# A change to a kernel

A Trainium2 kernel in raw Bass. Each change is traced through the code before it is run; then its result is given, and at the end why.

## The inputs

The reference program's inputs, by name, type and shape:

~~~text
L0_attn_x: float32 [4, 256, 256]
L0_attn_W_qkvz: float32 [12288, 256]
L0_attn_W_ba: float32 [64, 256]
L0_attn_conv_w: float32 [8192, 4]
L0_attn_dt_bias: float32 [32]
L0_attn_A_log: float32 [32]
L0_attn_norm_w: float32 [128]
L0_attn_W_out: float32 [256, 4096]
L0_ffn_sw1: float32 [2, 256, 176]
L0_ffn_sb1: float32 [2, 176]
L0_ffn_sw2: float32 [2, 176, 256]
L0_ffn_sb2: float32 [2, 256]
L0_ffn_rw1: float32 [32, 256, 176]
L0_ffn_rb1: float32 [32, 176]
L0_ffn_rw2: float32 [32, 176, 256]
L0_ffn_rb2: float32 [32, 256]
L0_ffn_router_w: float32 [256, 32]
L0_ffn_router_b: float32 [32]
~~~

## The kernel

This version passes the check below. Parts that the changes do not touch are left out, as marked.

~~~python
from contextlib import ExitStack
import numpy as np
import concourse.bass as bass
from concourse import mybir
F32 = mybir.dt.float32
F16 = mybir.dt.float16
U8 = mybir.dt.uint8
ALU = mybir.AluOpType
ACT = mybir.ActivationFunctionType
AX = mybir.AxisListType.X
P = 128
B, S, D = 4, 256, 256
TOK = B * S
NT = TOK // P
KT = D // P
HQK, HV, HD = 16, 32, 128
GW = 6 * HD
NLEV = 7
NE, NSH, DH = 34, 2, 176
TOPK = 6
NPAD = 8 - TOPK
MH = DH // 2
# ... lines 23 to 29 left out
def shape_constants():
# ... lines 31 to 39 left out
    lev = np.zeros((P, 10, P), np.float32)
# ... lines 41 to 46 left out
def build(nc, x, wqkvz, wba, convw, dtb, alog, normw, wout, w1, b1, w2, b2, rw, rb, c32, eye16, lev, out):
    ctx = ExitStack()
    with ctx:
        def sb(name, shape, dt=F32):
            return ctx.enter_context(nc.sbuf_tensor(name, shape, dt))
        def sem(name):
            return ctx.enter_context(nc.semaphore(name))
        bank = [ctx.enter_context(nc.psum_tensor(f"bank{i}", [P, 512], F32)) for i in range(8)]
        FB = bank[0:2]
        KQ_BANK, KB_BANK = bank[2], bank[3]
        X_BANK, WT_BANK = bank[4], bank[5]
        Y_BANK, R_BANK = bank[6], bank[7]
        cst = sb("cst", [P, 6, P])
        ident, strict, upper, below, ones = (cst[:, n, :] for n in range(5))
        mask2 = cst[:, 1:3, :]
        eye = sb("eye", [P, 4, P], F16)
# ... lines 63 to 80 left out
        wo = sb("wo", [P, 2, 2, D])
# ... lines 82 to 85 left out
        sq = sb("sq", [P, 2, TOK])
# ... lines 87 to 91 left out
        gm = sb("gm", [P, 2, 2, 2, P])
        ex = sb("ex", [P, 2, 2, 2, P])
# ... lines 94 to 100 left out
        l16 = sb("l16", [P, 2, 4, P], F16)
        t16 = sb("t16", [P, 2, 4, P], F16)
        u16 = sb("u16", [P, 2, 4, P], F16)
        x16 = sb("x16", [P, 2, 4, P], F16)
        u32 = sb("u32", [P, 2, 4, P])
        y0 = sb("y0", [P, 2, P])
# ... lines 107 to 128 left out
        s_const, s_w, s_wload, s_mconst, s_out = map(sem, ("s_const", "s_w", "s_wload", "s_mconst", "s_out"))
        s_w2load = sem("s_w2load")
        s_wload2 = sem("s_wload2")
        s_wload_odd = sem("s_wload_odd")
        s_ln, s_lna, s_tp, s_tpe, s_ba, s_gd, s_ga, s_gp = map(
            sem, ("s_ln", "s_lna", "s_tp", "s_tpe", "s_ba", "s_gd", "s_ga", "s_gp"))
        s_levm = sem("s_levm")
        s_apart = {e: sem(f"s_apart{n}") for n, e in enumerate((nc.vector.engine, nc.scalar.engine, nc.gpsimd.engine))}
        s_fill, s_empty, s_conv, s_silu, s_sq, s_rs, s_kq, s_sc, s_wos = map(
            sem, ("s_fill", "s_empty", "s_conv", "s_silu", "s_sq", "s_rs", "s_kq", "s_sc", "s_wos"))
        s_gm, s_kk, s_arg, s_mask, s_cross, s_exp, s_at, s_nt, s_l16, s_a32, s_tu = map(
            sem, ("s_gm", "s_kk", "s_arg", "s_mask", "s_cross", "s_exp", "s_at", "s_nt", "s_l16", "s_a32", "s_tu"))
        s_x, s_xev, s_wm, s_wtm, s_tup, s_uup, s_u32 = map(
            sem, ("s_x", "s_xev", "s_wm", "s_wtm", "s_tup", "s_uup", "s_u32"))
        s_y, s_y0, s_a, s_r, s_vn, s_p, s_r1, s_o, s_hsq, s_hz, s_ss, s_ln2, s_rr, s_ht, s_op, s_acc = map(
            sem, ("s_y", "s_y0", "s_a", "s_r", "s_vn", "s_p", "s_r1", "s_o", "s_hsq", "s_hz", "s_ss", "s_ln2",
                  "s_rr", "s_ht", "s_op", "s_acc"))
        s_mh, s_mr, s_mo, s_ma = map(sem, ("s_mh", "s_mr", "s_mo", "s_ma"))
        block = ctx.enter_context(nc.Block())
        def grp(gg, off, per, n):
            v = per * off + n
            return v if gg is None else gg * (2 * per) + v
        def wait_g(eng, s, G, per, n):
            gg, off = G
            if gg is None and per * off + n <= 0:
                return
            eng.wait_ge(s, grp(gg, off, per, n))
        def wait_u(eng, s, U, per, n):
            (gg, off), b = U
            wait_g(eng, s, (gg, off), 4 * per, per * b + n)
        def apart(eng):
            eng.sem_inc(s_apart[eng.engine], 1)
        def before(G, k):
            return (G[0], G[1] - k)
        def wait_e(eng, s, ee, p, per, n):
            v = per * p + n
            if isinstance(ee, int):
                if 2 * per * ee + v > 0:
                    eng.wait_ge(s, 2 * per * ee + v)
            else:
                eng.wait_ge(s, ee * (2 * per) + v)
        def experts(eng, expert):
            expert(0, 0)
            expert(0, 1)
# ... lines 173 to 222 stand in the diff
            return G[1] if G[0] is None else G[0] * 2 + G[1]
        @block.sync
        def _(sp):
            sp.dma_start(xs[:], x.rearrange("(t p) d -> p t d", p=P)).then_inc(s_const, 16)
            sp.dma_start(cst[:], c32).then_inc(s_const, 16)
            sp.dma_start(eye[:], eye16).then_inc(s_const, 16)
            sp.dma_start(sq[:].rearrange("p k t -> p (k t)")[:, 0:10 * P], lev.rearrange("p k i -> p (k i)")).then_inc(s_const, 16)
            sp.dma_start(wba_sb[:], wba.rearrange("(k p) n -> p k n", p=P)).then_inc(s_const, 16)
            sp.dma_start(dtb_sb[:], dtb.partition_broadcast(P)).then_inc(s_const, 16)
            sp.dma_start(alog_sb[:], alog.partition_broadcast(P)).then_inc(s_const, 16)
            sp.dma_start(nw_sb[:], normw).then_inc(s_const, 16)
            def load_group(F):
                q = F[1] % 2
                f = group_index(F)
                s = s_w if q == 0 else s_wload_odd
                wait_g(sp, s_fill, before(F, 2), FILLS, RANK[11] + 1)
                sp.dma_start(wt[:, q], wqkvz[:, :, bass.ds(f, 1), :].rearrange("p k o n -> p k (o n)")
                             ).then_inc(s, 16)
                wait_g(sp, s_conv, before(F, 2), 16, 16)
                sp.dma_start(cw[:, q], convw[:, bass.ds(f, 1)].rearrange("p o k c -> p (o k) c")).then_inc(s, 16)
                wait_g(sp, s_op, before(F, 2), 4, 4)
                sp.dma_start(wo[:, q], wout[:, bass.ds(f, 1)].rearrange("p o v n -> p (o v) n")).then_inc(s, 16)
            load_group((None, 0))
            load_group((None, 1))
            with sp.Fori(1, HQK // 2) as gg:
                load_group((gg, 0))
                load_group((gg, 1))
            sp.dma_start(b1s[:], b1).then_inc(s_mconst, 16)
            sp.dma_start(b2s[:], b2).then_inc(s_mconst, 16)
            sp.dma_start(rws[:], rw.rearrange("(k p) n -> p k n", p=P)).then_inc(s_mconst, 16)
            sp.dma_start(rbs[:], rb.partition_broadcast(P)).then_inc(s_mconst, 16)
            def load_expert(ee, p):
                s = (s_wload, s_wload2)[p]
                e = ee * 2 + p
                wait_e(sp, s_mo, ee, p, 4, -4)
                sp.dma_start(w1s[:, p], w1[bass.ds(e, 1)].rearrange("o (k p) n -> p (o k) n", p=P)).then_inc(s, 16)
                sp.dma_start(w2s[:, p], w2[bass.ds(e, 1)].rearrange("o (k p) n -> p (o k) n", p=MH)).then_inc(s, 16)
            sp.wait_ge(s_conv, 16 * HQK)
            experts(sp, load_expert)
            sp.wait_ge(s_gd, GD_OUT)
            sp.dma_start(out.rearrange("(t p) d -> p t d", p=P), acc[:]).then_inc(s_out, 16)
            sp.wait_ge(s_out, 16)
        def wait_weights(eng, F):
            gg, off = F
            s = s_w if off % 2 == 0 else s_wload_odd
            n = 48 * (off // 2 + 1)
            eng.wait_ge(s, n if gg is None else gg * 48 + n)
        @block.tensor
        def _(pe):
            pe.wait_ge(s_const, 128)
            def transpose_tokens(first, ready, ready_value):
                for n in range(4):
                    k, half = n // 2, n % 2
                    pe.wait_ge(ready, ready_value)
                    if n >= 2:
                        pe.wait_ge(s_tpe, first + n - 1)
                    for m in range(4):
                        mm = nc.tensor.transpose(FB[n % 2][:, m * P:(m + 1) * P],
                                                 xn[:, 4 * half + m, k * P:(k + 1) * P], ident)
                    mm.then_inc(s_tp, 1)
            transpose_tokens(0, s_gd, GD_LN1)
            pe.wait_ge(s_tpe, 4)
            for t in range(NT):
                for k in range(KT):
                    mm = nc.tensor.matmul(bank[2][:, t * 64:(t + 1) * 64], xnT[:, k, t * P:(t + 1) * P],
                                          wba_sb[:, k, :], start=(k == 0), stop=(k == KT - 1))
            mm.then_inc(s_ba, 1)
            pe.wait_ge(s_gd, GD_G)
            nc.tensor.matmul(bank[3][:, 0:256], upper, scal[:, C_G].rearrange("p h t -> p (h t)"), start=True, stop=True).then_inc(s_ba, 1)
            nc.tensor.matmul(bank[4][:, 0:256], below, scal[:, C_G].rearrange("p h t -> p (h t)"), start=True, stop=True).then_inc(s_ba, 1)
            pe.wait_ge(s_gd, GD_SCAL)
            def fill(F, n):
# ... lines 295 to 298 left out
                if n < 12:
# ... lines 300 to 303 left out
                    for k in range(KT):
                        mm = nc.tensor.matmul(dst[:, :], wt[:, q, k, col:col + HD],
                                              xnT[:, k, half * 512:(half + 1) * 512],
                                              start=(k == 0), stop=(k == KT - 1))
                elif n < 16:
                    wait_g(pe, s_sq, F, 2, (n - 12) // 2 + 1)
                    half = n % 2
                    mm = nc.tensor.matmul(dst[:, :], ones, sq[:, (n - 12) // 2, half * 512:(half + 1) * 512],
                                          start=True, stop=True)
                else:
                    wait_g(pe, s_silu, F, 2, 1)
                    for m in range(4):
# ... lines 316 to 323 stand in the diff
                nc.tensor.matmul(KQ_BANK[:, :], kq[:, q, b, 0, 0:P], kqf, start=True, stop=True).then_inc(s_kk, 1)
                wait_u(pe, s_gm, U, 1, 1)
# ... lines 326 to 344 stand in the diff
                        o, r = X_BANK[:, m * P:(m + 1) * P], T[:, m]
                    elif n == 5:
                        o = X_BANK[:, m * 64:(m + 1) * 64]
                        r = T[:, m].rearrange("p (a h c) -> p a h c", a=2, h=2)[:, :, 0]
                    else:
# ... lines 350 to 355 stand in the diff
                    for m in range(4):
                        if n < 5:
                            o, r = X_BANK[:, m * P:(m + 1) * P], X[:, m]
                        else:
                            o = X_BANK[:, m * 64:(m + 1) * 64]
                            r = X[:, m].rearrange("p (a h c) -> p a h c", a=2, h=2)[:, :, 0]
                        mm = nc.tensor.matmul(o, Ut[:, m], r, start=True, stop=True)
                    mm.then_inc(s_wm, 1)
                for m in range(4):
                    if n < 5:
                        o, l, r = WT_BANK[:, m * P:(m + 1) * P], X[:, m], Ut[:, m]
                    elif n == 5:
                        o, l = WT_BANK[:, m * 64:(m + 1) * 64], X[:, m]
                        r = Ut[:, m].rearrange("p (a h c) -> p a h c", a=2, h=2)[:, :, 1]
                    else:
# ... lines 371 to 377 stand in the diff
                    wait_g(pe, s_empty, G, FILLS, FILLS)
                    wait_u(pe, s_ln2, (G, b - 1), 1, 1)
                else:
                    wait_u(pe, s_r1, U, 2, 2)
                    wait_u(pe, s_vn, U, 6, 4)
                for v in range(2):
                    rhs = vtok[:, q, 2 * b, v] if c == 0 else r1[:, v]
# ... lines 385 to 390 stand in the diff
                    wait_u(pe, s_acc, (G, b - 1), 1, 1)
                for v in range(2):
# ... lines 393 to 398 stand in the diff
                                          start=False, stop=True, skip_group_check=True)
                mm.then_inc(s_y, 1)
            def p(U, _):
# ... lines 402 to 405 left out
            def o(U, k):
                (G, b), w, q = U, U[1] % 2, U[0][1] % 2
                if k == 0:
                    wait_u(pe, s_vn, U, 6, 6)
                    wait_u(pe, s_at, U, 2, 2)
                    for v in range(2):
                        for c in range(2):
                            dst = R_BANK[:, (2 * v + c) * P:(2 * v + c + 1) * P]
                            mm = nc.tensor.matmul(dst, vn[:, v, c], at[:, w, v, c], start=(v == 0 and c == 0),
                                                  stop=(c == 0), skip_group_check=True)
                            if c == 1:
# ... lines 417 to 422 stand in the diff
                    wait_u(pe, s_ht, U, 1, 1)
                    wait_g(pe, s_wos, G, 1, 1)
                    for c in range(2):
                        for v in range(2):
                            mm = nc.tensor.matmul(R_BANK[:, c * D:(c + 1) * D], hT[:, v, c], wo[:, q, v],
# ... lines 428 to 434 stand in the diff
            for t in range(NT):
                for k in range(KT):
                    mm = nc.tensor.matmul(bank[2][:, t * 32:(t + 1) * 32], xnT[:, k, t * P:(t + 1) * P],
                                          rws[:, k, :], start=(k == 0), stop=(k == KT - 1))
            mm.then_inc(s_ba, 1)
            pe.wait_ge(s_gd, GD_GATES)
            for half in range(2):
                for m in range(4):
                    t = 4 * half + m
                    mm = nc.tensor.transpose(FB[half][0:NE, m * P:(m + 1) * P], gates[:, t], ident)
                mm.then_inc(s_tp, 1)
            pe.wait_ge(s_tpe, 10)
            for t in range(NT):
                mm = nc.tensor.matmul(bank[4 + t // 2][:, (t % 2) * D:(t % 2 + 1) * D], gT[:, t * P:(t + 1) * P],
                                      b2s[:, :], start=True, stop=True)
            mm.then_inc(s_ba, 1)
            pe.wait_ge(s_gd, GD_MOE0)
            def expert(ee, p):
                s = (s_wload, s_wload2)[p]
                pe.wait_ge(s, ee * 32 + 32)
                for half in range(2):
                    for m in range(2):
                        n = 2 * half + m
                        wait_e(pe, s_mr, ee, p, 4, n - 3)
                        for k in range(KT):
                            mm = nc.tensor.matmul(bank[n][0:MH, :], w1s[:, p, k, m * MH:(m + 1) * MH],
                                                  xnT[:, k, half * 512:(half + 1) * 512],
                                                  start=(k == 0), stop=(k == KT - 1))
                        mm.then_inc(s_mh, 1)
                for i in range(4):
                    wait_e(pe, s_mr, ee, p, 4, 2 if i < 2 else 4)
                    wait_e(pe, s_ma, ee, p, 8, 2 * i - 6)
                    for t in (2 * i, 2 * i + 1):
                        for k in range(2):
                            mm = nc.tensor.matmul(bank[4 + i][:, (t % 2) * D:(t % 2 + 1) * D],
                                                  hid[:, p, k, t * P:(t + 1) * P], w2s[:, p, k, :],
                                                  start=(k == 0), stop=(k == 1))
                    mm.then_inc(s_mo, 1)
            experts(pe, expert)
# ... lines 474 to 479 stand in the diff
                nc.scalar.activation(lnv[:, :], mv[:, :, 1], ACT.Ln, bias=bias[:, 0:1]).then_inc(s_lna, 1)
                act.wait_ge(s_lna, count)
                nc.scalar.activation(rstd[:, :], lnv[:, :], ACT.Exp, scale=-0.5).then_inc(s_lna, 1)
            def copy_transposed(first):
                for n in range(4):
                    k, half = n // 2, n % 2
                    act.wait_ge(s_tp, first + n + 1)
# ... lines 487 to 491 left out
            nc.scalar.activation(za[:], ba[:, :, 0], ACT.Exp, scale=-1.0).then_inc(s_ga, 1)
            nc.scalar.activation(alog_sb[:], alog_sb[:], ACT.Exp).then_inc(s_ga, 1)
            act.wait_ge(s_gd, GD_ABS)
            nc.scalar.activation(zc[:], zc[:], ACT.Exp, scale=-1.0).then_inc(s_ga, 1)
# ... lines 496 to 499 left out
            nc.scalar.activation(za[:].rearrange("p t h -> p (t h)"), bank[3][:, 0:256], ACT.Exp).then_inc(s_ga, 1)
            nc.scalar.activation(zb[:].rearrange("p t h -> p (t h)"), bank[4][:, 0:256], ACT.Exp).then_inc(s_ga, 1)
            def fill(F, n):
# ... lines 503 to 507 left out
                if n < 8:
                    i = n // 2
                    wait_g(act, s_conv, before(F, 1), 16, 4 * i + 4)
                    ins = nc.scalar.copy(xpad[:, i, 2 * half:2 * half + 2, 3:S + 3],
                                         src[:, :].rearrange("p (b s) -> p b s", b=2))
                elif n < 12:
                    wait_g(act, s_hz, before(F, 2), 4, 4)
                    ins = nc.scalar.activation(zs[:, q, (n - 8) // 2, half * 512:(half + 1) * 512], src[:, :],
                                               ACT.Silu)
                elif n < 16:
                    i = (n - 12) // 2
                    wait_g(act, s_kq, before(F, 1), 2, i + 1)
                    ins = nc.scalar.activation(rs[:, i, half * 512:(half + 1) * 512], src[:, :], ACT.Ln,
                                               bias=bias[:, 1:2])
                else:
                    wait_g(act, s_r, before(F, 2), 8, 8)
# ... lines 524 to 529 stand in the diff
                wait_g(act, s_conv, F, 16, 16)
                nc.scalar.activation(sil[:, 2:4], sil[:, 2:4], ACT.Silu).then_inc(s_silu, 1)
            def norm(F, _):
# ... lines 533 to 541 stand in the diff
                nc.scalar.copy(cross[:, w], KQ_BANK[:, :].rearrange("p (k c i) -> p k c i", k=2, c=2)[:, :, 1]
                               ).then_inc(s_cross, 1)
# ... lines 544 to 557 stand in the diff
                else:
                    wait_u(act, s_wtm, U, 6, n - 1)
                if n < 5:
                    ins = nc.scalar.copy(x16[:, w].rearrange("p m c -> p (m c)"), X_BANK[:, :])
                elif n == 5:
                    ins = nc.scalar.copy(x16[:, w].rearrange("p m (a h c) -> p (m a) h c", a=2, h=2)[:, :, 0],
                                         X_BANK[:, 0:256].rearrange("p (m c) -> p m c", c=32))
# ... lines 565 to 578 stand in the diff
                for v in range(2):
                    nc.scalar.mul(vn[:, v, c], Y_BANK[:, v * P:(v + 1) * P], sc[:, q, C_BETA, v, 2 * b + c:2 * b + c + 1]
                                  ).then_inc(s_vn, 1)
                if c == 0:
                    for v in range(2):
                        nc.scalar.mul(v0s[:, v], Y_BANK[:, v * P:(v + 1) * P], sc[:, q, C_ELB, v, 2 * b:2 * b + 1]
                                      ).then_inc(s_vn, 1)
            def o(U, k):
# ... lines 587 to 592 stand in the diff
                                         ).then_inc(s_ln2, 1)
# ... lines 594 to 600 stand in the diff
            act.wait_ge(s_gd, GD_LMAX)
            nc.scalar.activation(lg[:, :, 2:34], lg[:, :, 2:34], ACT.Exp).then_inc(s_ga, 1)
# ... lines 603 to 606 left out
            def expert(ee, p):
                for half in range(2):
                    for m in range(2):
# ... lines 610 to 614 left out
                        nc.scalar.activation(hid[:, p, m, half * 512:(half + 1) * 512], bank[n][0:MH, :], ACT.Relu,
                                             bias=b1s[:, bass.ds(ee * 2 + p, 1), m].rearrange("p o -> p (o)")
# ... lines 617 to 620 left out
        def _(dve):
# ... lines 622 to 641 left out
            nc.vector.tensor_copy(levm[:].rearrange("p k i -> p (k i)"),
                                  sq[:].rearrange("p k t -> p (k t)")[:, 0:10 * P]).then_inc(s_levm, 1)
            dve.wait_ge(s_levm, 1)
# ... lines 645 to 677 left out
            def conv(F, i):
                q = F[1] % 2
                wait_g(dve, s_empty, F, FILLS, RANK[2 * i + 1] + 1)
                if i == 0:
                    wait_weights(dve, F)
                    wait_g(dve, s_fill, before(F, 1), FILLS, FILLS)
                if i == 2:
                    wait_g(dve, s_kq, before(F, 1), 2, 2)
                    wait_g(dve, s_sq, before(F, 1), 2, 2)
                dst = sil[:, i].rearrange("p (b s) -> p b s", b=B)
# ... lines 688 to 694 left out
            def norm(F, _):
                q, f = F[1] % 2, group_index(F)
                wait_g(dve, s_vn, before(F, 2), 24, 24)
                nc.vector.tensor_copy(sc[:, q], scal[:, :, bass.ds(f * 2, 2), :]).then_inc(s_sc, 1)
                wait_g(dve, s_kk, before(F, 2), 8, 8)
                for i in range(2):
# ... lines 701 to 709 stand in the diff
                nc.vector.tensor_tensor(kqm[:, w, 0], KQ_BANK[:, :].rearrange("p (k c i) -> p k c i", k=2, c=2)[:, :, 0],
                                        mask2, ALU.mult).then_inc(s_mask, 1)
# ... lines 712 to 717 stand in the diff
                wait_g(dve, s_sc, G, 1, 1)
                for v in range(2):
                    for c in range(2):
                        nc.vector.scalar_tensor_tensor(
                            out=nt[:, w, v, c], in0=kqm[:, w, c, 0], scalar=sc[:, q, C_BETA, v, 2 * b + c:2 * b + c + 1],
                            in1=ex[:, w, v, c], op0=ALU.mult, op1=ALU.mult).then_inc(s_nt, 1)
                wait_u(dve, s_nt, U, 4, 4)
                wait_u(dve, s_x, prev2, 6, 6)
# ... lines 726 to 732 stand in the diff
                quad = lambda a: a.rearrange("p (m c) -> p m c", m=4)
                wait_u(dve, s_wm, U, 6, n + 1) if n < 6 else None
                if n == 0:
                    wait_u(dve, s_tu, U, 2, 2)
                    wait_u(dve, s_l16, U, 1, 1)
                else:
                    wait_u(dve, s_tup, U, 6, n)
                    wait_u(dve, s_uup, U, 7, n)
                if n < 5:
                    apart(dve)
                    nc.vector.copy_predicated(T, by4(2 * n), quad(X_BANK[:, :])).then_inc(s_tup, 1)
                    if n == 0:
                        src = l16[:, w]
                    else:
                        src = quad(WT_BANK[:, :])
                        wait_u(dve, s_wtm, U, 6, n)
                    apart(dve)
                    nc.vector.copy_predicated(Ut, by4(2 * n + 1), src).then_inc(s_uup, 1)
                elif n == 5:
                    new = X_BANK[:, 0:256].rearrange("p (m a c) -> p m a c", m=4, a=2)
                    nc.vector.tensor_copy(T[32:64, :, 0:32], new[32:64, :, 0])
                    nc.vector.tensor_copy(T[96:128, :, 64:96], new[96:128, :, 1]).then_inc(s_tup, 1)
                    wait_u(dve, s_wtm, U, 6, n)
                    new = WT_BANK[:, 0:256].rearrange("p (m a c) -> p m a c", m=4, a=2)
                    nc.vector.tensor_copy(Ut[0:32, :, 32:64], new[0:32, :, 0])
                    nc.vector.tensor_copy(Ut[64:96, :, 96:128], new[64:96, :, 1]).then_inc(s_uup, 1)
# ... lines 759 to 765 stand in the diff
                    wait_u(dve, s_y, (G, b - 1), 4, 4)
                else:
                    wait_u(dve, s_y, U, 4, 2)
                    wait_u(dve, s_r1, U, 2, 2)
                src = vtok[:, q, 2 * b] if c == 0 else r1[:]
                nc.vector.tensor_tensor(rr[:], src, R_BANK[:, 0:256].rearrange("p (v d) -> p v d", v=2),
                                        ALU.subtract).then_inc(s_r, 1)
            def p(U, _):
# ... lines 774 to 781 left out
            def o(U, k):
                (G, b), q = U, U[0][1] % 2
                if k == 0:
                    wait_u(dve, s_hsq, U, 1, 1)
                    wait_u(dve, s_ht, (G, b - 1), 1, 1)
# ... lines 787 to 792 stand in the diff
                    nc.vector.tensor_tensor(hT[:].rearrange("p v c i -> p (v c i)"), hz[:], hrs[:], ALU.mult
                                            ).then_inc(s_ht, 1)
                else:
                    wait_u(dve, s_op, U, 1, 1)
                    wait_g(dve, s_acc, before(G, 1), 4, b + 1)
                    nc.vector.tensor_tensor(acc[:, 2 * b:2 * b + 2].rearrange("p t d -> p (t d)"),
# ... lines 799 to 805 stand in the diff
            settle()
# ... lines 807 to 844 left out
            def expert(ee, p):
                for i in range(4):
                    wait_e(dve, s_mo, ee, p, 4, i + 1)
                    for t in (2 * i, 2 * i + 1):
                        wait_e(dve, s_ma, ee, p, 8, t - 7)
                        nc.vector.scalar_tensor_tensor(
                            out=acc[:, t], in0=bank[4 + i][:, (t % 2) * D:(t % 2 + 1) * D],
                            scalar=gates[:, t, bass.ds(ee * 2 + p, 1)], in1=acc[:, t], op0=ALU.mult, op1=ALU.add
# ... lines 853 to 861 left out
        def _(pool):
# ... lines 863 to 866 left out
            pool.wait_ge(s_const, 128)
            pool.wait_ge(s_gp, GP_ZERO)
            def scale_wo(F, _):
                q = F[1] % 2
                wait_weights(pool, F)
                apart(pool)
                nc.gpsimd.tensor_scalar(wo[:, q], wo[:, q], nw_sb[:, 0:1], None, ALU.mult).then_inc(s_wos, 1)
            def square(F, _):
                wait_g(pool, s_silu, F, 2, 2)
# ... lines 876 to 884 stand in the diff
                    ins = nc.gpsimd.tensor_tensor(
                        gm[:, w, v], upper.unsqueeze(1).to_broadcast([P, 2, P]),
                        sc[:, q, C_G, v, 2 * b:2 * b + 2].unsqueeze(2).to_broadcast([P, 2, P]), ALU.mult)
                ins.then_inc(s_gm, 1)
                wait_u(pool, s_wtm, prev2, 6, 6)
                wait_u(pool, s_u32, prev2, 1, 1)
# ... lines 891 to 896 stand in the diff
                wait_u(pool, s_o, prev2, 1, 1)
                for v in range(2):
                    ins = nc.gpsimd.tensor_tensor(at[:, w, v], kqm[:, w, :, 1], ex[:, w, v], ALU.mult)
                ins.then_inc(s_at, 1)
                nc.gpsimd.tensor_tensor(qx[:, w], cross[:, w, 1:2].to_broadcast([P, 2, P]), exb[:, w], ALU.mult
                                        ).then_inc(s_at, 1)
                wait_u(pool, s_nt, U, 4, 4)
# ... lines 904 to 910 stand in the diff
                    wait_u(pool, s_y, (U[0], U[1] - 2), 4, 4)
# ... lines 912 to 918 stand in the diff
    a = {k: np.asarray(v) for k, v in inputs.items()}
# ... lines 920 to 922 left out
    c32, eye16, lev = shape_constants()
    wba = at("W_ba").reshape(HQK, 2, 2, D).transpose(1, 0, 2, 3).reshape(2 * HV, D).T
    cw = at("conv_w")
    cq, ck, cv = (c.reshape(HQK, -1, HD, 4) for c in (cw[:2048], cw[2048:4096], cw[4096:]))
    convw = np.concatenate([cv, ck, cq], axis=1).transpose(2, 0, 1, 3)
    feeds = {
        "x": at("x").reshape(TOK, D),
        "wqkvz": at("W_qkvz").T.reshape(KT, P, HQK, GW).transpose(1, 0, 2, 3),
# ... lines 931 to 956 left out
~~~

## The check

Each version is built for the chip and then run in the instruction-level simulator with its race detector on. The run must end, and the outputs must be finite and agree with the reference within bounds. A version can fail by a data race, a semaphore race, a deadlock, NaN or inf, wrong values, a read of memory that it has not written, or a refusal by the build. The simulator fills memory that was never written with NaN and refuses most reads of bytes that still belong to an earlier tile.

## Change 1, to the kernel above

~~~diff
--- before.py
+++ after.py
@@ -173,50 +173,59 @@
             with eng.Fori(1, NE // 2) as ee:
                 expert(ee, 0)
                 expert(ee, 1)
-        SLOT = [("lev", 0), ("y", 0), ("front", 0), ("lev", 1), ("front", 1), ("lev", 2), ("p", 0), ("front", 2),
-                ("lev", 3), ("y", 1), ("front", 3), ("lev", 4), ("o", 0), ("pre", 0), ("lev", 5), ("o", 1),
-                ("front", 4), ("lev", 6), ("front", 5)]
+        SLOT = [("levw", 0), ("y0", 0), ("levx", 1), ("front", 0), ("levw", 1), ("y1", 0), ("levx", 2), ("front", 1),
+                ("levw", 2), ("y2", 0), ("levx", 3), ("p", 0), ("levw", 3), ("front", 2), ("y0", 1), ("levx", 4),
+                ("pre", 0), ("levw", 4), ("y1", 1), ("front", 3), ("levx", 5), ("pre", 1), ("levw", 5), ("y2", 1),
+                ("front", 4), ("levx", 6), ("o", 0), ("levw", 6), ("front", 5), ("o", 1), ("front", 6), ("o", 2)]
         FRONT = {
             (0, 0): [("fill", 0)], (0, 1): [("fill", 1), ("conv", 0)], (0, 2): [("fill", 2)],
-            (0, 3): [("fill", 3), ("conv", 1)], (0, 4): [("fill", 4)], (0, 5): [("fill", 5), ("conv", 2)],
+            (0, 3): [("fill", 3), ("conv", 1)], (0, 4): [("fill", 4)], (0, 5): [("fill", 5)], (0, 6): [("conv", 2)],
             (1, 0): [("fill", 6)], (1, 1): [("fill", 7), ("conv", 3)],
-            (3, 0): [("silu", 0), ("fill", 8)], (3, 1): [("fill", 9)], (3, 2): [("fill", 10)],
-            (3, 3): [("fill", 11), ("sq", 0)], (3, 4): [("fill", 16)], (3, 5): [("fill", 17)],
-            (4, 0): [("fill", 12), ("fill", 13)], (4, 1): [("fill", 14), ("fill", 15)],
-            (4, 2): [("norm", 0)], (4, 3): [("fill", 18)], (4, 4): [("fill", 19)],
+            (1, 3): [("silu", 0), ("fill", 8)], (1, 4): [("fill", 9)], (1, 5): [("fill", 10)],
+            (1, 6): [("fill", 11), ("sq", 0)],
+            (2, 0): [("fill", 16)], (2, 1): [("fill", 12)], (2, 2): [("fill", 13)], (2, 3): [("fill", 14)],
+            (2, 4): [("fill", 15)], (2, 5): [("norm", 0)],
+            (3, 0): [("fill", 17)], (3, 1): [("fill", 18)], (3, 2): [("fill", 19)],
         }
         FILL_AT = [i for key in sorted(FRONT) for s, i in FRONT[key] if s == "fill"]
         RANK = {n: r for r, n in enumerate(FILL_AT)}
-        def run(engine_steps, G, front):
-            F = (G[0], G[1] + 1)
-            engine_steps["pre"](((G), 0), 0)
-            for slot in range(B + 1):
+        SOLVE = ("y0", "y1", "y2", "p", "o")
+        def unit(G, b):
+            return (before(G, -(b // B)), b % B)
+        def run(engine_steps, G, front=True, first=False, last=False):
+            F = before(G, -1)
+            for slot in range(B):
                 for what, k in SLOT:
                     if what == "front":
                         if front:
                             for part, n in FRONT.get((slot, k), ()):
                                 engine_steps[part](F, n)
-                    elif what == "lev":
-                        if slot < B:
-                            engine_steps["lev"]((G, slot), k)
                     elif what == "pre":
-                        if slot < B - 1:
-                            engine_steps["pre"]((G, slot + 1), 0)
-                    elif slot >= 1:
-                        engine_steps[what]((G, slot - 1), k)
+                        if not (last and slot == B - 1):
+                            engine_steps["pre"](unit(G, slot + 1), k)
+                    elif what in SOLVE:
+                        if not (first and slot == 0):
+                            engine_steps[what](unit(G, slot - 1), k)
+                    else:
+                        engine_steps[what](unit(G, slot), k)
         def whole_front(engine_steps, F):
             for key in sorted(FRONT):
                 for part, n in FRONT[key]:
                     engine_steps[part](F, n)
         def attention(eng, engine_steps):
             whole_front(engine_steps, (None, 0))
-            run(engine_steps, (None, 0), True)
-            run(engine_steps, (None, 1), True)
+            for k in range(2):
+                engine_steps["pre"](((None, 0), 0), k)
+            run(engine_steps, (None, 0), first=True)
+            run(engine_steps, (None, 1))
             with eng.Fori(1, HQK // 2 - 1) as gg:
-                run(engine_steps, (gg, 0), True)
-                run(engine_steps, (gg, 1), True)
-            run(engine_steps, (None, HQK - 2), True)
-            run(engine_steps, (None, HQK - 1), False)
+                run(engine_steps, (gg, 0))
+                run(engine_steps, (gg, 1))
+            run(engine_steps, (None, HQK - 2))
+            run(engine_steps, (None, HQK - 1), front=False, last=True)
+            for what, k in SLOT:
+                if what in SOLVE:
+                    engine_steps[what](((None, HQK - 1), B - 1), k)
         def nothing(_, __):
             pass
         def group_index(G):
@@ -316,8 +325,13 @@
                         t, v = 2 * (n - 16) + m // 2, m % 2
                         mm = nc.tensor.transpose(dst[:, m * P:(m + 1) * P], sil[:, v, t * P:(t + 1) * P], ident)
                 mm.then_inc(s_fill, 1)
-            def pre(U, _):
+            def pre(U, k):
                 (G, b), w, q = U, U[1] % 2, U[0][1] % 2
+                if k == 1:
+                    wait_u(pe, s_cross, U, 1, 1)
+                    nc.tensor.matmul(KQ_BANK[:, :], below, gm[:, w].rearrange("p v c i -> p (v c i)"),
+                                     start=True, stop=True).then_inc(s_arg, 1)
+                    return
                 wait_g(pe, s_kq, G, 2, 2)
                 wait_u(pe, s_exp, (G, b - 1), 2, 2)
                 kqf = kq[:, q, b].rearrange("p k s -> p (k s)")
@@ -326,19 +340,9 @@
                 nc.tensor.matmul(KB_BANK[:, 0:256], kq[:, q, b, 0, P:S], kq[:, q, b, :, P:S], start=True, stop=True)
                 nc.tensor.matmul(KB_BANK[:, 256:512], ones, gm[:, w, :, 1, :], start=True, stop=True
                                  ).then_inc(s_kk, 1)
-                wait_u(pe, s_cross, U, 1, 1)
-                nc.tensor.matmul(KQ_BANK[:, :], below, gm[:, w].rearrange("p v c i -> p (v c i)"),
-                                 start=True, stop=True).then_inc(s_arg, 1)
-            def level(U, n):
+            def levx(U, n):
                 w = U[1] % 2
-                L, T, Ut, X = l16[:, w], t16[:, w], u16[:, w], x16[:, w]
-                if n == 0:
-                    wait_u(pe, s_l16, U, 1, 1)
-                    wait_u(pe, s_xev, (U[0], U[1] - 1), 6, 6)
-                    for m in range(4):
-                        mm = nc.tensor.matmul(X_BANK[:, m * P:(m + 1) * P], L[:, m], eye[:, 0], start=True, stop=True)
-                    mm.then_inc(s_wm, 1)
-                    return
+                L, T = l16[:, w], t16[:, w]
                 wait_u(pe, s_tup, U, 6, n)
                 for m in range(4):
                     if n < 5:
@@ -350,6 +354,16 @@
                         o, r = X_BANK[:, m * 64:(m + 1) * 64], T[:, m, 0:64]
                     mm = nc.tensor.matmul(o, L[:, m], r, start=True, stop=True)
                 mm.then_inc(s_x, 1)
+            def levw(U, n):
+                w = U[1] % 2
+                L, Ut, X = l16[:, w], u16[:, w], x16[:, w]
+                if n == 0:
+                    wait_u(pe, s_l16, U, 1, 1)
+                    wait_u(pe, s_xev, (U[0], U[1] - 1), 6, 6)
+                    for m in range(4):
+                        mm = nc.tensor.matmul(X_BANK[:, m * P:(m + 1) * P], L[:, m], eye[:, 0], start=True, stop=True)
+                    mm.then_inc(s_wm, 1)
+                    return
                 wait_u(pe, s_xev, U, 6, n)
                 wait_u(pe, s_uup, U, 7, n)
                 if n < 6:
@@ -371,7 +385,7 @@
                         o, l, r = WT_BANK[0:64, m * 64:(m + 1) * 64], X[:, m, 0:64], Ut[:, m, 64:128]
                     mm = nc.tensor.matmul(o, l, r, start=True, stop=True)
                 mm.then_inc(s_wtm, 1)
-            def y(U, c):
+            def y0_(U, c):
                 (G, b), w, q = U, U[1] % 2, U[0][1] % 2
                 if c == 0:
                     wait_u(pe, s_u32, U, 1, 1)
@@ -385,6 +399,8 @@
                     mm = nc.tensor.matmul(Y_BANK[:, v * P:(v + 1) * P], u32[:, w, 2 * v + c], rhs,
                                           start=(v == 0), stop=False, skip_group_check=True)
                 mm.then_inc(s_y, 1)
+            def y1_(U, c):
+                (G, b), w = U, U[1] % 2
                 wait_u(pe, s_y0, U, 2, c + 1)
                 wait_u(pe, s_a32, U, 1, 1)
                 if c == 0:
@@ -393,6 +409,8 @@
                     mm = nc.tensor.matmul(R_BANK[:, v * P:(v + 1) * P], a32[:, w, 2 * v + c], y0[:, v],
                                           start=True, stop=True)
                 mm.then_inc(s_a, 1)
+            def y2_(U, c):
+                w = U[1] % 2
                 wait_u(pe, s_r, U, 2, c + 1)
                 for v in range(2):
                     mm = nc.tensor.matmul(Y_BANK[:, v * P:(v + 1) * P], u32[:, w, 2 * v + c], rr[:, v],
@@ -417,6 +435,7 @@
                                 mm = nc.tensor.matmul(dst, v0s[:, v], qx[:, w, v], start=False, stop=True,
                                                       skip_group_check=True)
                     mm.then_inc(s_o, 1)
+                elif k == 1:
                     wait_u(pe, s_hsq, U, 1, 1)
                     nc.tensor.matmul(Y_BANK[:, :], ones, hsq[:, :], start=True, stop=True).then_inc(s_ss, 1)
                 else:
@@ -428,7 +447,7 @@
                                                   start=(v == 0), stop=(v == 1))
                     mm.then_inc(s_op, 1)
             attention(pe, {"fill": fill, "conv": nothing, "silu": nothing, "sq": nothing, "norm": nothing,
-                           "pre": pre, "lev": level, "y": y, "p": p, "o": o})
+                           "pre": pre, "levx": levx, "levw": levw, "y0": y0_, "y1": y1_, "y2": y2_, "p": p, "o": o})
             transpose_tokens(4, s_gd, GD_LN2)
             pe.wait_ge(s_tpe, 8)
             pe.wait_ge(s_mconst, 64)
@@ -474,6 +493,7 @@
         @block.scalar
         def _(act):
             act.wait_ge(s_const, 128)
+            nc.scalar.preload_act_table_set("natural_log_exp_and_others")
             act.wait_ge(s_gp, GP_BIAS)
             def rsqrt_var(value, count):
                 act.wait_ge(s_gd, value)
@@ -524,6 +544,8 @@
                     t = 2 * (n - 16)
                     ins = nc.scalar.copy(vtok[:, q, t:t + 2], src[:, :].rearrange("p (t v d) -> p t v d", t=2, v=2))
                 ins.then_inc(s_empty, 1)
+                if n == 11:
+                    nc.scalar.preload_act_table_set("natural_log_exp_and_others")
             def silu(F, _):
                 wait_g(act, s_conv, F, 16, 8)
                 nc.scalar.activation(sil[:, 0:2], sil[:, 0:2], ACT.Silu).then_inc(s_silu, 1)
@@ -533,9 +555,15 @@
                 wait_g(act, s_empty, F, FILLS, RANK[15] + 1)
                 nc.scalar.activation(rs[:, 0], rs[:, 0], ACT.Exp, scale=-0.5).then_inc(s_rs, 1)
                 nc.scalar.activation(rs[:, 1], rs[:, 1], ACT.Exp, scale=-0.5, bias=bias[:, 2:3]).then_inc(s_rs, 1)
-            def pre(U, _):
+            def pre(U, k):
                 (G, b), w = U, U[1] % 2
                 prev2 = (G, b - 2)
+                if k == 1:
+                    wait_u(act, s_arg, U, 1, 1)
+                    wait_u(act, s_nt, prev2, 4, 4)
+                    nc.scalar.activation(ex[:, w].rearrange("p v c i -> p (v c i)"), KQ_BANK[:, :], ACT.Exp
+                                         ).then_inc(s_exp, 1)
+                    return
                 wait_u(act, s_mask, U, 2, 1)
                 wait_u(act, s_p, prev2, 1, 1)
                 wait_u(act, s_at, prev2, 2, 2)
@@ -544,14 +572,8 @@
                 wait_u(act, s_mask, U, 2, 2)
                 nc.scalar.activation(exb[:, w], KB_BANK[:, 256:512].rearrange("p (v i) -> p v i", v=2), ACT.Exp
                                      ).then_inc(s_exp, 1)
-                wait_u(act, s_arg, U, 1, 1)
-                wait_u(act, s_nt, prev2, 4, 4)
-                nc.scalar.activation(ex[:, w].rearrange("p v c i -> p (v c i)"), KQ_BANK[:, :], ACT.Exp
-                                     ).then_inc(s_exp, 1)
-            def level(U, n):
+            def levx(U, n):
                 w = U[1] % 2
-                if n == 0:
-                    return
                 wait_u(act, s_x, U, 6, n)
                 if n == 1:
                     wait_u(act, s_wtm, (U[0], U[1] - 2), 6, 6)
@@ -565,14 +587,16 @@
                 else:
                     ins = nc.scalar.copy(x16[:, w, :, 0:64], X_BANK[:, 0:256].rearrange("p (m c) -> p m c", c=64))
                 ins.then_inc(s_xev, 1)
-            def y(U, c):
-                (G, b), q = U, U[0][1] % 2
+            def y0_(U, c):
+                G, b = U
                 wait_u(act, s_y, U, 4, 2 * c + 1)
                 if c == 0:
                     wait_u(act, s_a, (G, b - 1), 2, 2)
                 else:
                     wait_u(act, s_a, U, 2, 1)
                 nc.scalar.copy(y0[:].rearrange("p v d -> p (v d)"), Y_BANK[:, 0:256]).then_inc(s_y0, 1)
+            def y2_(U, c):
+                (G, b), q = U, U[0][1] % 2
                 wait_u(act, s_y, U, 4, 2 * c + 2)
                 if c == 0:
                     wait_u(act, s_o, (G, b - 1), 1, 1)
@@ -587,6 +611,7 @@
                 if k == 0:
                     wait_u(act, s_o, U, 1, 1)
                     nc.scalar.activation(hsq[:, :], R_BANK[:, :], ACT.Square).then_inc(s_hsq, 1)
+                elif k == 1:
                     wait_u(act, s_ss, U, 1, 1)
                     wait_u(act, s_ht, (U[0], U[1] - 1), 1, 1)
                     nc.scalar.activation(hrs[:, :], Y_BANK[:, :], ACT.Ln, scale=1.0 / HD, bias=bias[:, 3:4]
@@ -594,7 +619,8 @@
                     wait_u(act, s_ln2, U, 1, 1)
                     nc.scalar.activation(hrs[:, :], hrs[:, :], ACT.Exp, scale=-0.5).then_inc(s_rr, 1)
             attention(act, {"fill": fill, "conv": nothing, "silu": silu, "sq": nothing, "norm": norm,
-                            "pre": pre, "lev": level, "y": y, "p": nothing, "o": o})
+                            "pre": pre, "levx": levx, "levw": nothing, "y0": y0_, "y1": nothing, "y2": y2_,
+                            "p": nothing, "o": o})
             rsqrt_var(GD_ST2, 3)
             rsqrt_var(GD_ST3, 5)
             copy_transposed(4)
@@ -701,9 +727,12 @@
                     wait_g(dve, s_rs, F, 2, i + 1)
                     nc.vector.tensor_tensor(kq[:, q, :, i], sil[:, 2 + i].rearrange("p (b s) -> p b s", b=B),
                                             rs[:, i].rearrange("p (b s) -> p b s", b=B), ALU.mult).then_inc(s_kq, 1)
-            def pre(U, _):
+            def pre(U, k):
                 (G, b), w, q = U, U[1] % 2, U[0][1] % 2
                 prev2 = (G, b - 2)
+                if k == 1:
+                    decayed(U)
+                    return
                 wait_u(dve, s_kk, U, 2, 1)
                 wait_u(dve, s_at, prev2, 2, 1)
                 wait_u(dve, s_nt, prev2, 4, 4)
@@ -712,6 +741,9 @@
                 wait_u(dve, s_kk, U, 2, 2)
                 nc.vector.tensor_tensor(kqm[:, w, 1], KB_BANK[:, 0:256].rearrange("p (k i) -> p k i", k=2),
                                         mask2, ALU.mult).then_inc(s_mask, 1)
+            def decayed(U):
+                (G, b), w, q = U, U[1] % 2, U[0][1] % 2
+                prev2 = (G, b - 2)
                 wait_u(dve, s_exp, U, 2, 2)
                 wait_u(dve, s_mask, U, 2, 2)
                 wait_u(dve, s_a32, prev2, 1, 1)
@@ -726,7 +758,7 @@
                 nc.vector.tensor_scalar(l16[:, w].rearrange("p m i -> p (m i)"),
                                         nt[:, w].rearrange("p v c i -> p (v c i)"), -1.0, None, ALU.mult
                                         ).then_inc(s_l16, 1)
-            def level(U, n):
+            def levw(U, n):
                 w = U[1] % 2
                 T, Ut = t16[:, w], u16[:, w]
                 by4 = lambda k: levm[:, k].unsqueeze(1).to_broadcast([P, 4, P])
@@ -759,7 +791,7 @@
                 else:
                     wait_u(dve, s_wtm, U, 6, n)
                     nc.vector.tensor_copy(Ut[0:64, :, 64:128], quad(WT_BANK[0:64, 0:256])).then_inc(s_uup, 1)
-            def y(U, c):
+            def y1_(U, c):
                 (G, b), q = U, U[0][1] % 2
                 wait_u(dve, s_a, U, 2, c + 1)
                 if c == 0:
@@ -787,6 +819,7 @@
                     nc.vector.tensor_tensor(hz[:].rearrange("p (v s) -> p v s", v=2),
                                             R_BANK[:, :].rearrange("p (v s) -> p v s", v=2),
                                             zs[:, q, :, b * S:(b + 1) * S], ALU.mult).then_inc(s_hz, 1)
+                elif k == 1:
                     wait_u(dve, s_hz, U, 1, 1)
                     wait_u(dve, s_rr, U, 1, 1)
                     wait_u(dve, s_op, (G, b - 1), 1, 1)
@@ -799,7 +832,8 @@
                                             acc[:, 2 * b:2 * b + 2].rearrange("p t d -> p (t d)"),
                                             R_BANK[:, :], ALU.add).then_inc(s_acc, 1)
             attention(dve, {"fill": nothing, "conv": conv, "silu": nothing, "sq": nothing, "norm": norm,
-                            "pre": pre, "lev": level, "y": y, "p": p, "o": o})
+                            "pre": pre, "levx": nothing, "levw": levw, "y0": nothing, "y1": y1_, "y2": nothing,
+                            "p": p, "o": o})
             dve.wait_ge(s_acc, 4 * HQK)
             statistics(acc, GD_ST2)
             normalize(acc, acc, 4)
@@ -876,9 +910,12 @@
                 wait_g(pool, s_kq, before(F, 1), 2, 2)
                 for i in range(2):
                     nc.gpsimd.tensor_tensor(sq[:, i], sil[:, 2 + i], sil[:, 2 + i], ALU.mult).then_inc(s_sq, 1)
-            def pre(U, _):
+            def pre(U, k):
                 (G, b), w, q = U, U[1] % 2, U[0][1] % 2
                 prev2 = (G, b - 2)
+                if k == 1:
+                    decayed(U)
+                    return
                 wait_g(pool, s_sc, G, 1, 1)
                 wait_u(pool, s_arg, prev2, 1, 1)
                 for v in range(2):
@@ -891,6 +928,8 @@
                 apart(pool)
                 nc.gpsimd.tensor_copy(t16[:, w], eye[:]).then_inc(s_tu, 1)
                 nc.gpsimd.tensor_copy(u16[:, w], eye[:]).then_inc(s_tu, 1)
+            def decayed(U):
+                w, prev2 = U[1] % 2, (U[0], U[1] - 2)
                 wait_u(pool, s_exp, U, 2, 2)
                 wait_u(pool, s_mask, U, 2, 2)
                 wait_u(pool, s_cross, U, 1, 1)
@@ -904,7 +943,7 @@
                 wait_u(pool, s_a, prev2, 2, 2)
                 nc.gpsimd.tensor_tensor(a32[:, w], nt[:, w].rearrange("p v c i -> p (v c) i"),
                                         ident.unsqueeze(1).to_broadcast([P, 4, P]), ALU.add).then_inc(s_a32, 1)
-            def level(U, n):
+            def levw(U, n):
                 if n == 6:
                     w = U[1] % 2
                     wait_u(pool, s_uup, U, 7, 7)
@@ -912,7 +951,8 @@
                     apart(pool)
                     nc.gpsimd.tensor_copy(u32[:, w], u16[:, w]).then_inc(s_u32, 1)
             attention(pool, {"fill": nothing, "conv": nothing, "silu": scale_wo, "sq": square, "norm": nothing,
-                             "pre": pre, "lev": level, "y": nothing, "p": nothing, "o": nothing})
+                             "pre": pre, "levx": nothing, "levw": levw, "y0": nothing, "y1": nothing, "y2": nothing,
+                             "p": nothing, "o": nothing})
 def kernel(**inputs):
     import concourse.bacc as bacc
     from concourse.bass_utils import run_bass_kernel_spmd
~~~

### Trace

1. Hunks in order.
- `SLOT`/`FRONT`: per-level steps become `levx`/`levw`, `y` becomes `y0/y1/y2`, `pre` has k = 0, 1, `o` has k = 0, 1, 2. Fill ranks change.
- `run`: B slots instead of B+1; `unit` carries the last unit of a group into slot 0 of the next run. `attention` gets a prologue and a tail.
- PE: `pre` split (KQ_BANK, s_arg); `levx` (X_BANK, s_x), `levw` (X_BANK, WT_BANK, s_wm, s_wtm); y split (Y_BANK, R_BANK, s_y, s_a); `o` gets `elif k == 1` (s_ss).
- ACT: two `preload_act_table_set` calls; `pre`, level, y and o split (s_exp, s_xev, s_y0, s_vn, s_hsq, s_ln2, s_rr).
- DVE: `pre` splits off `decayed` (nt, l16); `levw`, `y1_`, o split (s_hz, s_ht, s_acc).
- Pool: `pre` splits off `decayed` (at, qx, a32); `levw` (u32).
- The sync engine and `wait_weights` have no hunk.

2. Indices. `unit(G, -1)` gives `(before(G, 1), 3)`, and `unit(G, 4)` gives `(before(G, -1), 0)`. With G = (gg, 0) the first is (gg, -1): q = (-1) % 2 = 1, the odd group's buffer, and `grp` gives gg·2·per − per + n. With G = (gg, 1) the second is (gg, 2), q = 0. Fori runs gg = 1..6, groups 2..13, then 14 and 15, so each unit is issued once. The tail does unit 63's solve. This closes.

3. Fill ranks. Sorted keys give 0..11, 16, 12, 13, 14, 15, 17, 18, 19. `RANK[11] + 1` is 12 and `RANK[15] + 1` is 17; ACT's norm at (2,5) follows all four fills 12..15. conv 2 at (0,6) follows fills 4 and 5; conv 3 at (1,1) follows 6 and 7. The fill's bank choice is in lines left out.

4. Split `pre` on KQ_BANK: can the second matmul overwrite KQ while it is read? It waits `wait_u(pe, s_cross, U, 1, 1)`; ACT's cross copy waits s_mask 1, which is DVE's read of the same bank. The next unit's k = 0 waits s_exp 2 of the unit before, the read of the argument. KB_BANK is covered too, since exb waits s_mask 2. Closed.

5. Can Pool's `decayed` stall the ring? At slot s, `pre(s+1, 1)` waits `s_o` of unit s−1, which PE gives in `o` 0, later in the same slot. PE's route there is levx 5, pre 1, levw 5, y2, front 4, levx 6. These need DVE's levw and ACT's copies. DVE's own `decayed` waits s_exp, s_mask, s_a32 of s−1 and s_x of s−1, none from Pool's current step. Pool trails by a few steps and no cycle forms.

6. Buffers of group G−1 overwritten by F = G+1 while unit (G−1, 3) is solved in slot 0 of G.
- zs: fill 8 waits `s_hz, before(F, 2), 4, 4`; it sits at (1,3), after `o` 0 in slot 0.
- vtok: fill 16 waits `s_r` 8; it sits at (2,0).
- sc: norm waits `s_vn` 24 (6 per unit); it sits at (2,5).
All three waits are met by steps issued earlier.

7. wo: the sync engine waits `wait_g(sp, s_op, before(F, 2), 4, 4)` before loading wo[q] for F. The consumer `scale_wo` runs at (1,3), after `o` 2 in slot 0. But who else waits for that load? `wait_weights` uses `n = 48 * (off // 2 + 1)`, so it needs all three loads of the group, wo included. `conv` calls it: `if i == 0: wait_weights(dve, F)`, and conv 0 sits at FRONT (0, 1), in slot 0.

8. Numbers, first trip. In `run((None, 0), first=True)`, F = (None, 1): before(F, 2) is (None, −1), so 4·(−1)+4 = 0 and the wait is skipped. Slots 1, 2, 3 run `o` for units 0, 1, 2 of group 0. Each gives one `mm.then_inc(s_op, 1)` at k = 2, so s_op = 3 at the end of this run. Unit 3 of group 0 is left for slot 0 of the next run.

9. Second trip. `run((None, 1))` has F = (None, 2). DVE in slot 0 goes levw 0, front 0 (nothing), levw 1, y1 c = 0 and so on in SLOT order; `("front", 1)` comes after `("levx", 2)`, well before `("o", 0)`. There conv 0 calls wait_weights with off = 2: `s_w` ≥ 48·2 = 96.
s_w got 48 from group 0. The next 48 come from `load_group((1, 0))`, whose third DMA waits s_op for before((1, 0), 2) = (1, −2): 1·8 + 4·(−2) + 4 = 4. So the wo load needs s_op ≥ 4, and s_op is 3; s_w can reach 80 at most.

10. Can the fourth s_op come anyway? It is PE's `o` k = 2 for (group 0, b = 3), at the end of slot 0. PE there executes `wait_u(pe, s_ht, U, 1, 1)`. s_ht is raised by DVE's `o` k = 1 for that unit, which DVE issues after front 1, behind the blocked conv. The VectorE queue is strict FIFO by the Trainium skill's PSUM page, and the wait stands in DVE's own stream, so nothing behind it runs. The cycle is DVE conv 0 → s_w 96 → wo DMA → s_op 4 → PE o 2 → s_ht → DVE o 1 → DVE conv 0.

11. Does another increment break it? The sync block is printed whole: s_w is raised only in `load_group` with q = 0, and group 1 goes to s_wload_odd. s_op appears as an increment only after the wo matmul. The old `run` ran a fifth slot, so unit 3's `o` had finished inside its own run before the next conv 0; that drain was removed while the combined 48-count wait stayed. The cycle does not depend on timing.

12. Earlier failures. The table preloads add no tensor operand. Y_BANK in group 0: `o` 1 waits s_hsq, which follows s_o and s_vn 6; the next y waits s_ln2. R_BANK: y1 c = 0 waits s_acc of the previous unit. X_BANK: levw 0 waits s_xev 6. No race is seen before the stall.

13. Ranking: the hang at slot 0 of the second run is certain on every schedule, and nothing printed fails before it. The forecast is a deadlock: DVE waits for s_w 96, the sync engine for s_op 4, PE for work behind DVE's wait.

Verdict before the run: it deadlocks (chance of passing: 3 in 100).

### Result

The version deadlocked.

~~~text
DeadlockException: Deadlock detected!
simulate(): machine quiescent with 13 timeline(s) still parked — deadlock:
  Core 0: PE waits for SP, SP waits for PE.
  The program has branches, so an instruction said to be still to come may never run.
  Core 0: PE is stuck at I-906 (Matmult, kernel.py:314): s_w (Sem101) is 80 and must be >= 96. SP I-82 (DMACopy, kernel.py:248) adds 16 on each pass of its loop, and SP is stuck in that loop at I-10648; 2 more instructions would add to it.
  Core 0: SP is stuck at I-10648 (FusedRegOps, just before kernel.py:253): s_op (Sem161) is 3 and must be >= 4. PE I-1048 (Matmult, kernel.py:446) would add 1, but comes 113 instructions after I-906, where PE is stuck; 20 more instructions would add to it.
  Core 0: ACT is stuck at I-4978 (EventSemaphore, just before kernel.py:531): s_fill (Sem120) is 40 and must be >= 41. PE I-907 (Matmult, kernel.py:314) would add 1, but comes 1 instruction after I-906, where PE is stuck; 79 more instructions would add to it.
  Core 0: DVE is stuck at I-7181 (EventSemaphore, just before kernel.py:775): s_wm (Sem142) is 25 and must be >= 26. PE I-913 (Matmult, kernel.py:376) would add 1, but comes 6 instructions after I-906, where PE is stuck; 118 more instructions would add to it.
  Core 0: PL is stuck at I-10046 (EventSemaphore, just before kernel.py:938): s_exp (Sem134) is 10 and must be >= 12. ACT I-5009 (Activation, kernel.py:573) would add 1, but comes 21 instructions after I-4978, where ACT is stuck; 37 more instructions would add to it.
~~~

## Trying a fix

Steps 7 to 10 found this cycle: s_w is 80, not 96, because SP holds the wo load until s_op reaches 4 and it is 3. The message shows PE itself parked at line 314, probably in a fill, rather than DVE in conv. The wo load needs its own count.

~~~diff
--- before.py
+++ after.py
@@ -131,4 +131,6 @@
         s_wload2 = sem("s_wload2")
         s_wload_odd = sem("s_wload_odd")
+        s_wo = sem("s_wo")
+        s_wo_odd = sem("s_wo_odd")
         s_ln, s_lna, s_tp, s_tpe, s_ba, s_gd, s_ga, s_gp = map(
             sem, ("s_ln", "s_lna", "s_tp", "s_tpe", "s_ba", "s_gd", "s_ga", "s_gp"))
@@ -251,5 +253,6 @@
                 sp.dma_start(cw[:, q], convw[:, bass.ds(f, 1)].rearrange("p o k c -> p (o k) c")).then_inc(s, 16)
                 wait_g(sp, s_op, before(F, 2), 4, 4)
-                sp.dma_start(wo[:, q], wout[:, bass.ds(f, 1)].rearrange("p o v n -> p (o v) n")).then_inc(s, 16)
+                sp.dma_start(wo[:, q], wout[:, bass.ds(f, 1)].rearrange("p o v n -> p (o v) n")
+                             ).then_inc((s_wo, s_wo_odd)[q], 16)
             load_group((None, 0))
             load_group((None, 1))
@@ -275,6 +278,6 @@
             gg, off = F
             s = s_w if off % 2 == 0 else s_wload_odd
-            n = 48 * (off // 2 + 1)
-            eng.wait_ge(s, n if gg is None else gg * 48 + n)
+            n = 32 * (off // 2 + 1)
+            eng.wait_ge(s, n if gg is None else gg * 32 + n)
         @block.tensor
         def _(pe):
@@ -903,5 +906,5 @@
             def scale_wo(F, _):
                 q = F[1] % 2
-                wait_weights(pool, F)
+                wait_g(pool, (s_wo, s_wo_odd)[q], F, 8, 16 - 8 * q)
                 apart(pool)
                 nc.gpsimd.tensor_scalar(wo[:, q], wo[:, q], nw_sb[:, 0:1], None, ALU.mult).then_inc(s_wos, 1)
~~~

Filling and conv now need only wt and cw, 32 per group of one parity, and neither load waits for the unit still being solved. scale_wo alone waits for wo, after o 2 has raised s_op. PE reads wo behind s_wos, so the order holds. The risks are a left-out line that counts s_w by 48, and a race or stall of the new schedule that the hang hid; both look small. Chance of passing: 82 in 100.

The patched version passed the check.

The run confirms that giving wo a count of its own ends the deadlock; it was not run on a chip. The patch cures the fault and gives up no printed overlap, only two more semaphores. "Steps 7 to 10 found this cycle" is too broad: step 10's ring passes through DVE, the reported one through PE and SP alone. The new schedule stays.

## Why change 1 failed

The new `run` moves `o` of a group's last unit into slot 0 of the next `run`; the old fifth slot finished it inside its own run, which is what protected the combined count.

The deciding rule is the code's own wait counts: a wait for the full count of several loads needs every one of them to finish. A chip would hang too (not run), since no engine passes an unmet wait.

The trace in hindsight. The forecast of a deadlock was right. Steps 7 to 9 decided it: s_w stops at 80, 96 is wanted, and the wo load needs s_op 4 against 3.

Step 10 is false on the ring that closes: "The cycle is DVE conv 0". The reported ring is PE and SP alone, with PE waiting for s_w at fill 0 of group 2: line 314 is the printed matmul in `fill`, and s_fill is 40, two groups of 20. DVE stops earlier, at levw 1, and does not reach conv 0.

Step 13 is false in "DVE waits for s_w 96" and "PE for work behind DVE's wait": PE waits for s_w and DVE waits behind PE.

The line that gives PE this wait is left out; that it calls `wait_weights` is inferred from the message and the patched pass. The printed conv wait would close a ring of its own. Steps 4 to 6 and 12, on races, a stall and buffer reuse, have support from the patched version's pass in the simulator.

To carry over. When a schedule change carries a group's last consumer into the next group's run, check each wait on a combined load count: no load in it may depend, directly or through other engines, on work that stands behind that wait.
